# A change to a kernel

A Trainium2 kernel in raw Bass for eight cores. Each change is traced through the code before it is run; then its result is given, and at the end why.

## The inputs

From the reference program:

~~~python
kernel_name = 'mk_decoder_preln_d1_seqx_r4_973a48'
~~~

The reference program's inputs, by name, type and shape, before any split over the cores:

~~~text
x: float32 [8, 512, 256]
ctx_1024: float32 [8, 512, 256]
L0_attn_W_in: float32 [768, 256]
L0_attn_W_out: float32 [256, 256]
L0_attn_f_w1: float32 [2, 64, 1]
L0_attn_f_b1: float32 [2, 64]
L0_attn_f_w2: float32 [2, 256, 64]
L0_attn_f_b2: float32 [2, 256]
L0_xattn_ifgate_w: float32 [16, 768]
L0_xattn_ifgate_b: float32 [16]
L0_xattn_outnorm_w: float32 [256]
L0_ffn_W1: float32 [1024, 256]
L0_ffn_b1: float32 [1024]
L0_ffn_W2: float32 [256, 1024]
L0_ffn_b2: float32 [256]
~~~

## The kernel

This version passes the check below. Parts that the changes do not touch are left out, as marked.

~~~python
from contextlib import ExitStack
import numpy as np
from concourse import mybir
F32 = mybir.dt.float32
F32R = mybir.dt.float32r
BF16 = mybir.dt.bfloat16
ALU = mybir.AluOpType
ACT = mybir.ActivationFunctionType
AX_X = mybir.AxisListType.X
P = 128
CORES = 8
L, D = 512, 256
NT = L // P
KT = D // P
HALF = L // 2
ORDER, HID = 2, 64
NFFT = 2 * L
FJ = 4
WORKED = (1, 0, 2, 3)
MATS = 12
NS = 2 * FJ
FC = NS * P
LN_EPS = 1e-5
NH, DH = 8, 32
HT = P // DH
# ... lines 26 to 36 left out
ROUND = 1.5 * 2.0**23
# ... lines 38 to 42 left out
EXPONENT_MASKED = (2, 6, 7)
# ... lines 44 to 47 left out
SCORE_BANKS = (0, 1, 4, 5)
VECTOR_SCORES = (0, 1, 6, 7)
SCALAR_SCORES = (2, 3, 4, 5)
# ... lines 51 to 64 left out
def transform_tables():
# ... lines 66 to 73 left out
    fwd = np.stack([m[:, j * P:(j + 1) * P] for m, j in mats], axis=1)
    w = np.full(FJ * P, 2.0 / NFFT)
    w[0] = 1.0 / NFFT
    inv = np.stack([(m * w)[:, j * P:(j + 1) * P].T for m, j in mats], axis=1)
# ... lines 78 to 81 left out
    sums = np.concatenate([hc[:, :HALF], hs[:, HALF:], nyq, 0 * nyq], axis=1)
    hs[:, 0] = 0.0
    diffs = np.concatenate([hc[:, HALF:], hs[:, :HALF]], axis=1)
    tile = lambda a: a.reshape(HALF // P, P, -1).transpose(1, 0, 2)
    t = np.arange(L)
    full_s = np.sin(2 * np.pi / NFFT * np.outer(t, k)).sum(0)
    fsum = full_s[HALF:].reshape(2, P).T
    f = lambda a: np.ascontiguousarray(a, dtype=np.float32)
    return f(fwd), f(inv), f(tile(sums)), f(tile(diffs)), f(fsum)
# ... lines 91 to 114 stand in the diff
        self.eng, self.sem, self.n = eng, sem, 0
    def mark(self, ins):
        self.n += 1
        ins.then_inc(self.sem, 1)
    def then(self, ins):
        self.mark(ins)
        self.eng.wait_ge(self.sem, self.n)
def decoder_layer(nc, t_in, c_in, out):
    main = ExitStack()
    with main:
        def put(stack, name, shape, dt=F32):
            return stack.enter_context(nc.sbuf_tensor(name, shape, dt))
        def sb(name, shape, dt=F32):
            return put(main, name, shape, dt)
        def sem(name):
            return main.enter_context(nc.semaphore(name))
        bank = [main.enter_context(nc.psum_tensor(f"bank{i}", [P, 512], F32)) for i in range(8)]
        res = sb("res", [P, NT, D])
# ... lines 133 to 141 left out
        rounder = sb("rounder", [P, 1])
        ident = sb("ident", [P, P])
        identb = sb("identb", [P, P], BF16)
        ones = sb("ones", [P, P])
        awake = sb("awake", [P, L], BF16)
        onesrow = sb("onesrow", [NH, L])
# ... lines 148 to 159 left out
        w2q = sb("w2q", [P, FT * D], F32R)
        qsum = sb("qsum", [P, 2])
        qden = sb("qden", [P, 2])
# ... lines 163 to 172 stand in the diff
        heads = sb("heads", [P, GV])
        pa = ExitStack()
        fspec = put(pa, "fspec", [P, FC])
# ... lines 176 to 181 stand in the diff
        inv = put(pa, "inv", [P, MATS, P])
        xn_t = put(pa, "xn_t", [P, KT, L])
        xf = put(pa, "xf", [P, 2, KT, 2, P])
        xff = put(pa, "xff", [P, 2, KT, 2, P])
        vg = put(pa, "vg", [P, 2, 2, 2, D])
        vf2 = put(pa, "vf2", [P, 2, 2, D])
        g2 = put(pa, "g2", [P, KT, L])
        eo = put(pa, "eo", [P, 2, 2, D])
        minus = put(pa, "minus", [P, 2, D])
# ... lines 191 to 200 stand in the diff
        xn = put(pw, "xn", [P, NT, D])
        pw.close()
        gm = put(pa, "gm", [P, 4, 2, D])
        prod = put(pa, "prod", [P, 2, 4, D])
        spec = put(pa, "spec", [P, 2, 2, D])
        pa.close()
        pb = ExitStack()
        qn = put(pb, "qn", [P, NT, D])
        q_t = put(pb, "q_t", [P, KT, L])
# ... lines 210 to 239 left out
        x3h = put(pc, "x3h", [P, KT, L], F32R)
        x3l = put(pc, "x3l", [P, KT, L], F32R)
        ff = put(pc, "ff", [P, 4, HALF])
        ffh = put(pc, "ffh", [P, 4, HALF], F32R)
        ffl = put(pc, "ffl", [P, 4, HALF], F32R)
        pc.close()
        own_v, own_p = sem("own_v"), sem("own_p")
        s_ldx = [sem(f"s_ldx{i}") for i in range(2)]
        s_ldf, s_ldsum, s_lddif, s_ldw2, s_win, s_fwd, s_inv, s_wout = (sem(n) for n in (
# ... lines 249 to 255 stand in the diff
        s_midp, s_mid, s_fs, s_fsa, s_fsv, s_filt, s_filta = (sem(n) for n in (
            "s_midp", "s_mid", "s_fs", "s_fsa", "s_fsv", "s_filt", "s_filta"))
        s_var, s_rstd = sem("s_var"), sem("s_rstd")
        s_xn, s_tp, s_xt, s_xtv, s_xf = sem("s_xn"), sem("s_tp"), sem("s_xt"), sem("s_xtv"), sem("s_xf")
        s_vp, s_va, s_vv = sem("s_vp"), sem("s_va"), sem("s_vv")
        s_f, s_m, s_fu, s_specc, s_specs, s_first, s_b = (sem(n) for n in (
            "s_f", "s_m", "s_fu", "s_specc", "s_specs", "s_first", "s_b"))
        s_e1, s_e2 = sem("s_e1"), sem("s_e2")
        s_gm, s_gmp, s_vsum, s_v1 = sem("s_gm"), sem("s_gmp"), sem("s_vsum"), sem("s_v1")
        s_g2p, s_g2 = sem("s_g2p"), sem("s_g2")
        s_minus, s_eo, s_v2, s_v2p, s_op, s_res = (sem(n) for n in ("s_minus", "s_eo", "s_v2", "s_v2p", "s_op", "s_res"))
        s_gathered = sem("s_gathered")
        s_qs, s_qp, s_qr, s_qa, s_qc, s_quant = (sem(n) for n in ("s_qs", "s_qp", "s_qr", "s_qa", "s_qc", "s_quant"))
        s_qn, s_qtp, s_qt, s_qtv, s_gp, s_th = (sem(n) for n in ("s_qn", "s_qtp", "s_qt", "s_qtv", "s_gp", "s_th"))
        s_fabs, s_fexp, s_fln, s_gi, s_lsg, s_rowi, s_rowf = (sem(n) for n in (
            "s_fabs", "s_fexp", "s_fln", "s_gi", "s_lsg", "s_rowi", "s_rowf"))
        s_sc, s_sca, s_scv, s_scm, s_aw, s_awh, s_mx, s_ms, s_split, s_aw0 = (sem(n) for n in (
            "s_sc", "s_sca", "s_scv", "s_scm", "s_aw", "s_awh", "s_mx", "s_ms", "s_split", "s_aw0"))
        s_ek, s_ent, s_en, s_vs, s_st, s_bd, s_ip, s_in = (sem(n) for n in (
            "s_ek", "s_ent", "s_en", "s_vs", "s_st", "s_bd", "s_ip", "s_in"))
        s_dx, s_ed, s_pm, s_pmp, s_pv, s_num, s_numa, s_sq, s_ng = (sem(n) for n in (
            "s_dx", "s_ed", "s_pm", "s_pmp", "s_pv", "s_num", "s_numa", "s_sq", "s_ng"))
        s_rms, s_rln, s_rf, s_rb = sem("s_rms"), sem("s_rln"), sem("s_rf"), sem("s_rb")
        s_x3, s_xp, s_xh, s_xl, s_fp, s_fr, s_flp, s_fl, s_fo, s_ob = (sem(n) for n in (
# ... lines 280 to 286 left out
        def wait_scored(eng, h):
            if h in VECTOR_SCORES:
                eng.wait_ge(s_scv, VECTOR_SCORES.index(h) + 1)
            elif h in POOL_MASKED:
                eng.wait_ge(s_scm, POOL_MASKED.index(h) + 1)
            else:
                eng.wait_ge(s_sca, SCALAR_SCORES.index(h) + 1)
        def weighed(n):
            i, h = n // TWINS, 2 * (n % TWINS)
            two, hs = slice(i * HALF, (i + 1) * HALF), slice(h, h + 2)
# ... lines 297 to 312 stand in the diff
            sp.dma_start(w1n[:].rearrange("p (k n) -> p k n", k=KT),
                         t_in["w1_t"].rearrange("(k p) n -> p k n", p=P)).then_inc(s_w1, 16)
            sp.dma_start(w2n[:].rearrange("p (f n) -> p f n", f=FT),
                         t_in["w2_t"].rearrange("(f p) n -> p f n", p=P)).then_inc(s_w2, 16)
            sp.dma_start(wout[:], t_in["w_out_t"].rearrange("(k p) n -> p k n", p=P)).then_inc(s_wout, 16)
# ... lines 318 to 327 stand in the diff
            sp.dma_start(gain[:], t_in["norm_w"].partition_broadcast(P)).then_inc(s_late, 16)
            sp.dma_start(b2c[:], t_in["b2"].partition_broadcast(P)).then_inc(s_late, 16)
            sp.dma_start(b1c[:], t_in["b1"].rearrange("(f p) -> p f", p=P),
                         allow_slow_non_contiguous=True).then_inc(s_late, 16)
            for i, tiles in enumerate(RESULTS):
                sp.wait_ge(s_ob, i + 1)
                sp.dma_start(out.rearrange("(t p) d -> p t d", p=P)[:, tiles], ob[:, tiles]).then_inc(s_out, 16)
            sp.wait_ge(s_out, 16 * len(RESULTS))
        @block.gpsimd
        def _(pool):
            own = Own(pool, own_p)
            own.then(pool.memset(ident[:], 0.0))
# ... lines 340 to 346 stand in the diff
                pool.tensor_tensor(rstd[:, i, two], var[:, i, two], half[:, 0:len(range(NT)[two])], ALU.pow).then_inc(s_rstd, 1)
            def spectrum(g):
                pool.wait_ge(s_m, g + 1)
                if g >= 2:
                    pool.wait_ge(s_b, g - 1)
                m = prod[:, g % 2]
# ... lines 353 to 368 stand in the diff
            pool.tensor_tensor(gm[:, 2], eo[:, 0], vg[:, 1, 1], ALU.mult).then_inc(s_gmp, 1)
            pool.wait_ge(s_gmp, 1)
            pool.wait_ge(s_gm, 2)
            pool.tensor_tensor(eo[:, 0], gm[:, 0], gm[:, 1], ALU.add).then_inc(s_vsum, 1)
            pool.memset(cv[:, :, :, DH:V1], 1.0)
            for j in range(FJ):
                spectrum(FJ + j)
# ... lines 376 to 379 left out
            pool.tensor_tensor(v2[:, :, to], ypm[:, 1, :, n], g2[:, :, to], ALU.mult).then_inc(s_v2p, 1)
# ... lines 381 to 385 left out
            pool.tensor_scalar(gain1[:], gain[:], 1.0, None, ALU.add).then_inc(s_gain, 1)
            pool.wait_ge(s_gain, 1)
            def masked(h):
                pool.wait_ge(s_sca, SCALAR_SCORES.index(h) + 1)
                pool.tensor_tensor(sc[:, h].rearrange("p (c t) -> p c t", c=NT), sc[:, h].rearrange("p (c t) -> p c t", c=NT),
                                   causal[:].unsqueeze(1).to_broadcast([P, NT, P]), ALU.mult).then_inc(s_scm, 1)
# ... lines 392 to 395 left out
            pool.tensor_tensor(aw2[DH:DH + NH], aw[:].rearrange("h (i c s) -> h i c s", i=2, c=2)[:, :, 0],
                               aw2[0:NH].bitcast(F32), ALU.subtract).then_inc(s_aw0, 1)
# ... lines 398 to 401 left out
            pool.tensor_tensor(msum[:], lf[:], mx[:], ALU.add).then_inc(s_ms, 1)
            pool.wait_ge(s_en, 1)
            pool.wait_ge(s_ms, 1)
            def weighted(c):
                i0 = c * (c + 1) // 2
                w = en[:, i0:i0 + c + 1].unsqueeze(3).to_broadcast([P, c + 1, NH, V1])
                pool.tensor_tensor(vs[:, i0:i0 + c + 1], cv[:, 0:c + 1], w, ALU.mult).then_inc(s_vs, 1)
            def weigh_all(n0, n1):
                for n in range(n0, n1):
                    if n in POOL_DECAYS:
# ... lines 412 to 415 left out
                        pool.tensor_tensor(to, score, decay, ALU.mult).then_inc(s_pmp, 1)
# ... lines 417 to 420 left out
            pool.tensor_scalar(floor[:], en[:, PAIRS + NT - 1:NEN], DEN_EPS, None, ALU.add).then_inc(s_floor, 1)
            def gained(i):
# ... lines 423 to 426 left out
                pool.tensor_tensor(ng[:, two], num[:, two, :, 0:DH], gain1[:].rearrange("p (h e) -> p h e", h=NH).unsqueeze(1)
                                   .to_broadcast([P, 2, NH, DH]), ALU.mult).then_inc(s_ng, 1)
            def residual_bias(i):
                two = slice(2 * i, 2 * i + 2)
                pool.tensor_tensor(rb[:, two], res3[:, two], b2c[:].unsqueeze(1).to_broadcast([P, 2, D]), ALU.add).then_inc(s_rb, 1)
            gained(0)
            weigh_all(7, 8)
            inverse_root(5, 2, slice(0, 2))
# ... lines 435 to 437 left out
                pool.tensor_tensor(ffl[:, n % 4], ff[:, n % 4], ffh[:, n % 4].bitcast(F32), ALU.subtract).then_inc(s_flp, 1)
            inverse_root(6, 2, slice(2, 4))
            residual_bias(0)
# ... lines 441 to 454 stand in the diff
            act.wait_ge(s_mid, 1)
            sines = 3 * HALF
            plus, minus_ = midway[:, 0:1], midway[:, 1:2]
            act.activation(fspec[:, 0:P], bank[0][:, 0:P], ACT.Identity, bias=plus)
            act.activation(fspec[:, P:HALF], bank[0][:, P:HALF], ACT.Identity, bias=minus_)
            act.activation(fspec[:, sines:FC:2], bank[0][:, HALF:L:2], ACT.Identity, bias=plus)
            act.activation(fspec[:, sines + 1:FC:2], bank[0][:, HALF + 1:L:2], ACT.Identity, bias=minus_).then_inc(s_fsa, 1)
            act.wait_ge(s_tp, 1)
            act.activation(xn_t[:, 0], bank[3][:], ACT.Copy).then_inc(s_xt, 1)
            def filter_copy(i, n, banks):
                act.wait_ge(s_filt, n)
                for o, where in enumerate(banks):
                    act.activation(filt[:, o, 2 * i:2 * i + 2], bank[where][:].rearrange("p (n d) -> p n d", d=D),
                                   ACT.Copy).then_inc(s_filta, 1)
# ... lines 469 to 482 stand in the diff
            def second_differences(o):
                for pm in range(2):
                    act.wait_ge((s_b if pm else (s_e1, s_e2)[o]), (o + 1) * FJ if pm else 1)
                    if o == 0:
                        act.activation(minus[:, pm], bank[pm][:, D:2 * D], ACT.Copy).then_inc(s_minus, 1)
                    else:
                        act.activation(minus[:, pm].rearrange("p (k n) -> p k n", k=KT),
                                       bank[4 + pm][:].rearrange("p (k s n) -> p k s n", k=KT, s=2)[:, :, 1],
                                       ACT.Copy).then_inc(s_minus, 1)
            def first_slot(o):
# ... lines 493 to 496 left out
                act.activation(spec[0:1, n % 2], prod[0:1, n % 2, 0:2], ACT.Copy).then_inc(s_first, 1)
# ... lines 498 to 504 left out
            def scale_round(i, wn):
                act.wait_ge(s_qr, i + 1)
                act.activation(wn[:], wn[:], ACT.Copy, bias=ROUND, scale=qrec[:, i:i + 1]).then_inc(s_qa, 1)
            def take_off(i, wn, wq):
                act.wait_ge(s_qc, i + 1)
                act.activation(wq[:], wn[:], ACT.Identity, bias=rounder[:]).then_inc(s_quant, 1)
# ... lines 511 to 515 left out
            for i, t in enumerate(UNFOLDED):
                act.wait_ge(s_gathered, i + 1)
                act.activation(res2[:, t], bank[PROJECTED_BANKS[i]][:, 0:D], ACT.Copy).then_inc(s_res, 1)
            for i in range(2):
                act.wait_ge(s_qtp, 2 * i + 1)
                act.activation(q_t[:, 0, i * HALF:(i + 1) * HALF], bank[(6, 4)[i]][:, i * HALF:(i + 1) * HALF], ACT.Copy).then_inc(s_qt, 1)
# ... lines 522 to 527 left out
            act.activation(fln[:], fexp[:], ACT.Ln, bias=ones[:, 0:1]).then_inc(s_fln, 1)
            def scores(h):
                act.wait_ge(s_sc, h + 1)
                act.activation(sc[:, h], bank[SCORE_BANKS[h % HT]][:], ACT.Copy, scale=float(DH) ** -0.5).then_inc(s_sca, 1)
            scores(2)
            act.wait_ge(s_aw, 1)
            for c in range(2):
                act.activation(aw2[2 * DH * c:2 * DH * c + NH],
                               aw[:].rearrange("h (i c s) -> h i c s", i=2, c=2)[:, :, c], ACT.Copy).then_inc(s_awh, 1)
# ... lines 537 to 554 left out
            act.activation(en[:, 0:PAIRS], bank[2][:, 0:PAIRS * NH].rearrange("p (n r) -> p n r", r=NH), ACT.Copy).then_inc(s_en, 1)
# ... lines 556 to 569 left out
            act.activation(num[:, 0], bank[4][:, 0:HV].rearrange("p (h e) -> p h e", h=NH), ACT.Copy).then_inc(s_numa, 1)
            act.wait_ge(s_numa, 1)
            squares(0, slice(0, 1)).then_inc(s_sq, 1)
            act.wait_ge(s_ent, 2)
            act.activation(en[:, PAIRS:NEN], bank[2][:, PAIRS * NH:NEN * NH].rearrange("p (n r) -> p n r", r=NH),
                           ACT.Copy).then_inc(s_en, 1)
# ... lines 576 to 582 left out
            squares(1, slice(1, 2)).then_inc(s_sq, 1)
# ... lines 584 to 586 left out
            def upper(i):
                two = slice(i * HALF, (i + 1) * HALF)
                for k in range(KT):
                    act.wait_ge(s_xp, 2 * i + k + 1)
                    act.activation(x3h[:, k, two], bank[X3_BANKS[i][k]][:, two], ACT.Copy).then_inc(s_xh, 1)
# ... lines 592 to 594 left out
            squares(3, slice(3, 4)).then_inc(s_sq, 1)
            act.wait_ge(s_late, 64)
            for n in range(FF_STEPS):
# ... lines 598 to 603 left out
                act.activation(ffh[:, n % 4], bank[b][:, 0:HALF], ACT.Relu, bias=b1c[:, f:f + 1])
                if n == 1:
                    guess(1)
                act.activation(ff[:, n % 4], bank[b][:, 0:HALF], ACT.Relu, bias=b1c[:, f:f + 1]).then_inc(s_fr, 1)
        @block.tensor
        def _(pe):
            def stay_awake(n, where):
# ... lines 611 to 630 stand in the diff
                        rows = slice(o * HID, (o + 1) * HID)
# ... lines 632 to 658 stand in the diff
                g, j = o * FJ + n, WORKED[n]
                if g >= 2:
                    pe.wait_ge(s_fu, g - 1)
                for cs in (1, 0) if o else (0, 1):
# ... lines 663 to 665 left out
                    for i, u in enumerate(folds):
                        last = pe.matmul(bank[6 + g % 2][:, cs * D:(cs + 1) * D], fwd[:, matrix(j, cs) + i],
# ... lines 668 to 671 left out
            def backward1(n):
# ... lines 673 to 675 left out
                for cs in range(2) if j < FJ // 2 else (1, 0):
                    pe.wait_ge(s_specs if cs else s_specc, n + 1)
                    for i, u in enumerate(second_folds(j, cs)):
                        last = pe.matmul(bank[part(j, cs)][:, u * D:(u + 1) * D], inv[:, matrix(j, cs) + i],
                                         spec[:, n % 2, cs], start=(n == 0), stop=(n == FJ - 1),
                                         skip_group_check=True)
# ... lines 682 to 684 left out
            def backward2(n):
# ... lines 686 to 688 left out
                for cs in range(2) if j < FJ // 2 else (1, 0):
                    pe.wait_ge(s_specs if cs else s_specc, FJ + n + 1)
                    folds, m = second_folds(j, cs), matrix(j, cs)
                    for k in range(KT):
                        last = pe.matmul(bank[4 + part(j, cs)][:, k * HALF + folds[0] * P:k * HALF + (folds[-1] + 1) * P],
                                         spec[:, n % 2, cs, k * P:(k + 1) * P],
                                         inv[:, m:m + len(folds)].rearrange("p s a -> p (s a)"),
                                         start=(n == 0 and k == 0), stop=(n == FJ - 1), skip_group_check=True)
                    if n == FJ - 1 and part(j, cs) == 0:
# ... lines 698 to 701 left out
                    last = pe.matmul(bank[2 + k][:], win[:, c, 2 * D + k * P:2 * D + (k + 1) * P], xn_t[:, c],
                                     start=(c == 0), stop=(c == KT - 1))
                last.then_inc(s_g2p, 1)
# ... lines 705 to 727 stand in the diff
            def gates(q, c):
                src, w = (q_t, wg) if q else (k_t, wkv)
                for k in range(KT):
                    last = pe.matmul(bank[3][:, c * 2 * NH:(c + 1) * 2 * NH], src[:, k, c * P:(c + 1) * P], w[:, k],
                                     start=False, stop=(q and k == KT - 1),
                                     skip_group_check=True)
# ... lines 734 to 740 stand in the diff
            gates(False, 0)
            forward(1, 0)
            forward(1, 1)
# ... lines 744 to 754 left out
            pe.wait_ge(s_fu, 2 * FJ)
# ... lines 756 to 767 left out
            for i, t in enumerate(UNFOLDED):
                pe.wait_ge(s_qn, i + 1)
                for k in range(KT):
                    last = pe.transpose(bank[(6, 4)[t // 2] + k][:, t * P:(t + 1) * P], qn[:, t, k * P:(k + 1) * P], ident[:])
                    if i >= 2:
                        last.then_inc(s_qtp, 1)
            stay_awake(1, 2)
            for i in range(2):
                pe.wait_ge(s_qt, i + 1)
                pe.wait_ge(s_qtv, i + 1)
# ... lines 778 to 807 stand in the diff
                    pe.wait_ge(s_ed, n - 2)
                if n == 0:
                    pe.wait_ge(s_aw0, 1)
                    pe.wait_ge(s_split, 2)
                for e in range(2):
# ... lines 813 to 821 stand in the diff
                for n in range(n0, n1):
                    last = pe.transpose(bank[2][:, n * NH:(n + 1) * NH], ek[:, n], ident[0:NH, 0:NH])
                last.then_inc(s_ent, 1)
# ... lines 825 to 856 left out
            pe.wait_ge(s_cast, 32)
# ... lines 858 to 865 left out
            pe.wait_ge(s_sca, len(SCALAR_SCORES))
            pe.wait_ge(s_scv, len(VECTOR_SCORES))
# ... lines 868 to 932 left out
            for n in range(FF_STEPS - FF_AHEAD, FF_STEPS):
                project(n)
        @block.vector
# ... lines 936 to 949 stand in the diff
                    last = dve.bn_aggr(mv[:, i, t], stats[:, i, t])
                own.mark(last)
            def variances(i, tiles):
                dve.tensor_scalar(var[:, i, tiles], mv[:, i, tiles, 1], LN_EPS, None, ALU.add).then_inc(s_var, 1)
            def token_stats(i, src, tiles):
                for t in range(tiles.start, tiles.stop):
                    last = dve.bn_stats(stats[:, i, t], src[:, t])
                own.mark(last)
                aggregate(i, tiles)
                dve.wait_ge(own_v, own.n)
                variances(i, tiles)
            def normalise(n, i, src, dst, done, two):
                dve.wait_ge(s_rstd, n)
# ... lines 963 to 971 stand in the diff
            for i in range(2):
                dve.wait_ge(s_ldx[i], 16)
# ... lines 974 to 981 stand in the diff
            dve.wait_ge(s_xt, 1)
            for pm, op in enumerate((ALU.add, ALU.subtract)):
                dve.tensor_tensor(xf[:, pm, :, 0], xn_t[:, :, 0:P], xn_t[:, :, L - 1:L - 1 - P:-1], op)
                dve.tensor_tensor(xf[:, pm, :, 1], xn_t[:, :, HALF - 1:P - 1:-1], xn_t[:, :, HALF:HALF + P], op).then_inc(s_xf, 1)
# ... lines 986 to 1009 stand in the diff
                dve.wait_ge(s_f, g + 1)
                if g >= 2:
                    dve.wait_ge(s_specc, g - 1)
                if o == 0 and n == 0:
                    dve.wait_ge(s_filta, 2 * ORDER)
                if o == 0 and j == 0:
                    dve.wait_ge(s_fixed, 1)
                if o == 0 and n == FJ // 2:
                    dve.wait_ge(s_biased, 2 * ORDER)
# ... lines 1019 to 1023 left out
                dve.tensor_tensor(m[:, 0:2], both, filt[:, o, j:j + FJ + 1:FJ], ALU.mult).then_inc(s_m, 1)
                dve.tensor_tensor(m[:, 2], xs, filt[:, o, j], ALU.mult)
                dve.tensor_tensor(m[:, 3], xc, filt[:, o, FJ + j], ALU.mult).then_inc(s_fu, 1)
# ... lines 1027 to 1029 left out
                dve.tensor_tensor(spec[:, g % 2, 1], m[:, 2], m[:, 3], ALU.add).then_inc(s_specs, 1)
# ... lines 1031 to 1034 left out
            def clip(i, wn):
                dve.wait_ge(s_qa, i + 1)
                dve.tensor_scalar(wn[:], wn[:], ROUND + 1.0, ROUND - 1.0, ALU.min, ALU.max).then_inc(s_qc, 1)
# ... lines 1038 to 1040 left out
            def unfold_tokens(pm):
                dve.wait_ge(s_minus, pm + 1)
                unfold(bank[pm][:, 0:D], minus[:, pm], eo[:, pm, 0], eo[:, pm, 1])
            def unfold_channels(pm, far):
                n = slice(HALF - 1, P - 1, -1) if far else slice(0, P)
                dve.tensor_tensor(eo[:, pm, :, n], bank[4 + pm][:].rearrange("p (k s n) -> p k s n", k=KT, s=2)[:, :, 0],
                                  minus[:, pm].rearrange("p (k n) -> p k n", k=KT),
                                  ALU.subtract if far else ALU.add).then_inc(s_eo, 1)
            def joined(t):
                n = conv_tokens(t)
                own.mark(dve.tensor_tensor(ypm[:, t // 2, :, n], eo[:, 0, :, n], eo[:, 1, :, n], ALU.add if t < 2 else ALU.subtract))
            def gated(t):
                n, to = conv_tokens(t), gated_tokens(t)
                dve.tensor_tensor(v2[:, :, to], ypm[:, t // 2, :, n], g2[:, :, to], ALU.mult).then_inc(s_v2, 1)
# ... lines 1055 to 1067 stand in the diff
            own.then(dve.tensor_tensor(gm[:, 3], eo[:, 1], vg[:, 0, 1], ALU.mult))
            dve.wait_ge(s_gmp, 1)
            own.then(dve.tensor_tensor(eo[:, 1], gm[:, 2], gm[:, 3], ALU.add))
# ... lines 1071 to 1088 left out
            dve.wait_ge(own_v, own.n)
# ... lines 1090 to 1094 left out
            dve.wait_ge(own_v, own.n - 1)
            gated(0)
            dve.wait_ge(own_v, own.n)
# ... lines 1098 to 1107 left out
            dve.wait_ge(own_v, own.n)
# ... lines 1109 to 1112 left out
            dve.wait_ge(own_v, own.n)
# ... lines 1114 to 1117 left out
            for i in range(2):
                dve.wait_ge(s_qtp, 2 * i + 2)
                dve.tensor_copy(q_t[:, 1, i * HALF:(i + 1) * HALF], bank[(7, 5)[i]][:, i * HALF:(i + 1) * HALF]).then_inc(s_qtv, 1)
            clip(1, w2n)
            def scores(h):
                dve.wait_ge(s_sc, h + 1)
                dve.scalar_tensor_tensor(sc[:, h].rearrange("p (c t) -> p c t", c=NT),
                                         bank[SCORE_BANKS[h % HT]][:].rearrange("p (c t) -> p c t", c=NT), float(DH) ** -0.5,
                                         causal[:].unsqueeze(1).to_broadcast([P, NT, P]), ALU.mult, ALU.mult).then_inc(s_scv, 1)
# ... lines 1127 to 1262 left out
def kernel(x, ctx_1024, L0_attn_W_in, L0_attn_W_out, L0_attn_f_w1, L0_attn_f_b1, L0_attn_f_w2, L0_attn_f_b2,
# ... lines 1264 to 1270 left out
    f_w2b = np.stack([np.concatenate([w2[0], b2[0], rest]), np.concatenate([b2[1], rest, w2[1]])])
# ... lines 1272 to 1279 left out
    dram = lambda name, a, kind="ExternalInput": nc.dram_tensor(name, a.shape, mybir.dt.from_np(a.dtype), kind=kind).ap()
    t_in = {n: dram(f"in_{n}_dram", a) for n, a in per_core[0].items()}
    c_in = {n: dram(f"table_{n}_dram", a) for n, a in consts.items()}
# ... lines 1283 to 1288 left out
~~~

## The check

Each version is built for the chip and then run in the instruction-level simulator with its race detector on. The run must end, and the outputs must be finite and agree with the reference within bounds. A version can fail by a data race, a semaphore race, a deadlock, NaN or inf, wrong values, a read of memory that it has not written, or a refusal by the build. The simulator fills memory that was never written with NaN and refuses most reads of bytes that still belong to an earlier tile. The race detector takes semaphore waits and drains, with what follows from them, as order. Queue order serves between TensorE's matmuls and transposes, except in the row-tile case below; on another engine it does not order a compute instruction's write after an earlier compute instruction's read, whatever the distance. It also counts as data races, when nothing orders them, two engines on one PSUM bank and 32-partition quadrant, reads included; two matmuls from different row tiles of one tiling mode into one bank and quadrant; and two Pool instructions in which different Q7 cores both read or both write the same 16 partitions, the cores being counted from each operand's start partition. A wait on an engine's compute instruction covers its earlier compute instructions. Most reads of SBUF or PSUM bytes last written under another tensor's name are refused, padding included.

## Change 1, to the kernel above

~~~diff
--- before.py
+++ after.py
@@ -91,24 +91,20 @@
 def tables():
     fwd, inv, sums, diffs, fsum = transform_tables()
     line = np.linspace(0.0, 1.0, L, dtype=np.float32)
-    time = np.zeros((P, 11), np.float32)
+    moments = np.ones((2, FJ, P), np.float32)
     for i in range(2):
         m = np.arange(i * P, (i + 1) * P)
-        time[:, 2 * i] = line[m]
-        time[:, 2 * i + 1] = line[np.minimum(L - m, L - 1)]
-    time[:, 4] = line[HALF]
-    time[1:, 5], time[1:, 6] = 1.0, -1.0
-    time[0, 7:11] = 1.0, -1.0, 1.0, 0.0
+        moments[0, 2 * i], moments[0, 2 * i + 1] = line[m], line[np.where(m, L - m, HALF)]
     s, t = np.arange(P)[:, None], np.arange(P)[None, :]
     mask = np.tile(np.where(s <= t, 0.0, NEG), (1, 2)).astype(np.float32)
     causal = (s <= t).astype(np.float32)
     head = np.arange(P)[:, None] // DH == np.arange(GV)[None, :] // V1
     heads = (head / np.sqrt(DH)).astype(np.float32)
-    pick = np.zeros((P, NH, 2, P), np.float32)
+    pick = np.zeros((P, NH, 2), np.float32)
     for h in range(NH):
         for c in range(2):
             pick[2 * DH * c + h, h, c], pick[2 * DH * c + DH + h, h, c] = 1.0, 1.0
-    return {"fwd": fwd, "inv": inv, "sums": sums, "diffs": diffs, "fsum": fsum, "time": time,
+    return {"fwd": fwd, "inv": inv, "sums": sums, "diffs": diffs, "fsum": fsum, "moments": moments,
             "mask": mask, "causal": causal, "heads": heads, "pick": pick}
 class Own:
     def __init__(self, eng, sem):
@@ -163,10 +159,9 @@
         qrec = sb("qrec", [P, 2])
         ctx = sb("ctx", [P, NT, D])
         k_t = sb("k_t", [P, KT, L])
-        k_z = sb("k_z", [P, HT, KT, L])
         cv = sb("cv", [P, NT, NH, V1])
         mx2 = sb("mx2", [P, L], F32R)
-        pick = sb("pick", [P, NH, 2, P], F32R)
+        pick = sb("pick", [P, NH, 2], F32R)
         aw2 = sb("aw2", [P, 2, P], F32R)
         mask = sb("mask", [P, HALF], BF16)
         causal = sb("causal", [P, P])
@@ -176,6 +171,7 @@
         fw2 = put(pa, "fw2", [P, D])
         fb2 = put(pa, "fb2", [P, ORDER, D])
         fb0 = put(pa, "fb0", [1, ORDER, D])
+        fbrow = put(pa, "fbrow", [1, ORDER, D])
         fsum = put(pa, "fsum", [P, 2])
         filt = put(pa, "filt", [P, ORDER, NS, D])
         fwd = put(pa, "fwd", [P, MATS, P])
@@ -191,10 +187,11 @@
         ypm = vf2
         v2 = put(pa, "v2", [P, KT, L])
         pw = ExitStack()
-        time = put(pw, "time", [P, 11])
+        sign = put(pw, "sign", [P, 6])
+        moments = put(pw, "moments", [2, FJ, P])
         midway = put(pw, "midway", [P, 2])
-        fwb = put(pw, "fwb", [P, 2, P])
-        feat = put(pw, "feat", [P, 5, P])
+        fwb = put(pw, "fwb", [2, P])
+        feat = put(pw, "feat", [P, FJ, P])
         fold = put(pw, "fold", [P, 2, 2, P])
         sums = put(pw, "sums", [P, 2, L + 2])
         diffs = put(pw, "diffs", [P, 2, L])
@@ -249,7 +246,7 @@
             "s_ldf", "s_ldsum", "s_lddif", "s_ldw2", "s_win", "s_fwd", "s_inv", "s_wout"))
         s_ctx, s_keys, s_gate, s_w1, s_w2, s_late, s_causal, s_cast, s_out = (sem(n) for n in (
             "s_ctx", "s_keys", "s_gate", "s_w1", "s_w2", "s_late", "s_causal", "s_cast", "s_out"))
-        s_awake, s_ident, s_kzero = (sem(n) for n in ("s_awake", "s_ident", "s_kzero"))
+        s_awake, s_ident, s_sign, s_fbp, s_fb2 = (sem(n) for n in ("s_awake", "s_ident", "s_sign", "s_fbp", "s_fb2"))
         s_ldb2, s_ldfs, s_fb0, s_fixed, s_biased = (sem(n) for n in ("s_ldb2", "s_ldfs", "s_fb0", "s_fixed", "s_biased"))
         s_wkv, s_gain, s_floor = sem("s_wkv"), sem("s_gain"), sem("s_floor")
         s_feat, s_silu, s_fold = sem("s_feat"), sem("s_silu"), sem("s_fold")
@@ -297,16 +294,10 @@
             return pmat[:, hs, two], sc[:, hs, two], edec[:, hs]
         @block.sync
         def _(sp):
-            sp.dma_start(fwb[:].rearrange("p a n -> p (a n)"), t_in["f_wb"].partition_broadcast(P)).then_inc(s_ldf, 16)
-            sp.dma_start(time[:], c_in["time"]).then_inc(s_ldf, 16)
+            x = t_in["x"].rearrange("(i t p) d -> i p t d", i=2, p=P)
+            sp.dma_start(res[:, 0:2], x[0]).then_inc(s_ldx[0], 16)
             sp.dma_start(sums[:], c_in["sums"]).then_inc(s_ldsum, 16)
-            x = t_in["x"].rearrange("(i t p) d -> i p t d", i=2, p=P)
-            for i in range(2):
-                sp.dma_start(res[:, 2 * i:2 * i + 2], x[i]).then_inc(s_ldx[i], 16)
             sp.dma_start(diffs[:], c_in["diffs"]).then_inc(s_lddif, 16)
-            for o in range(ORDER):
-                rows = slice(o * HID, (o + 1) * HID)
-                sp.dma_start(fw2[rows], t_in["f_w2b"][o, rows]).then_inc(s_ldw2, 16)
             sp.dma_start(win[:], t_in["w_in_t"].rearrange("(k p) n -> p k n", p=P)).then_inc(s_win, 16)
             sp.dma_start(fwd[:], c_in["fwd"]).then_inc(s_fwd, 16)
             sp.dma_start(inv[:], c_in["inv"]).then_inc(s_inv, 16)
@@ -318,10 +309,6 @@
             sp.dma_start(wg[:], t_in["gate_t"].rearrange("(k p) n -> p k n", p=P)).then_inc(s_gate, 16)
             sp.dma_start(gb[:], t_in["gate_b"].unsqueeze(0)).then_inc(s_gate, 16)
             sp.dma_start(k_t[:], t_in["ctx_t"].rearrange("(k p) t -> p k t", p=P)).then_inc(s_keys, 16)
-            sp.wait_ge(s_kzero, 1)
-            for j in range(HT):
-                rows = slice(j * DH, (j + 1) * DH)
-                sp.dma_start(k_z[rows, j], t_in["ctx_t"].rearrange("(k p) t -> p k t", p=P)[rows]).then_inc(s_keys, 16)
             sp.dma_start(ctx[:], t_in["ctx"].rearrange("(t p) d -> p t d", p=P)).then_inc(s_ctx, 16)
             sp.dma_start(causal[:], c_in["causal"]).then_inc(s_causal, 16)
             sp.dma_start(heads[:], c_in["heads"]).then_inc(s_late, 16)
@@ -340,7 +327,14 @@
             pool.affine_select(out=ident[:], in_=ident[:], compare_op=ALU.not_equal, fill=1.0, base=0,
                                pattern=[[-1, P]], channel_multiplier=1).then_inc(s_ident, 1)
             own.then(pool.memset(half[:], -0.5))
-            pool.memset(rounder[:], -ROUND)
+            own.then(pool.memset(sign[:], 0.0))
+            for n, value in enumerate((1.0, -1.0)):
+                own.then(pool.memset(sign[:, n:n + 1], value))
+            own.then(pool.memset(sign[0:1, 0:2], 0.0))
+            for n, value in enumerate((1.0, -1.0, 1.0)):
+                own.mark(pool.memset(sign[0:1, 2 + n:3 + n], value))
+            pool.wait_ge(own_p, own.n)
+            pool.memset(rounder[:], -ROUND).then_inc(s_sign, 1)
             pool.memset(ones[:], 1.0)
             def inverse_root(n, i, two):
                 pool.wait_ge(s_var, n)
@@ -353,16 +347,15 @@
                 pool.tensor_tensor(spec[:, g % 2, 0], m[:, 0], m[:, 1], ALU.subtract).then_inc(s_specc, 1)
             inverse_root(1, 0, slice(0, 2))
             inverse_root(2, 0, slice(2, 4))
-            pool.memset(k_z[:], 0.0).then_inc(s_kzero, 1)
-            pool.dma_start(pick[:], c_in["pick"]).then_inc(s_cast, 16)
-            pool.dma_start(mask[:], c_in["mask"]).then_inc(s_cast, 16)
-            pool.wait_ge(s_ldb2, 32)
+            pool.wait_ge(s_fb2, 1)
             pool.tensor_scalar(fb0[:], fb2[0:1], float(L), None, ALU.mult).then_inc(s_fb0, 1)
             pool.wait_ge(s_fb0, 1)
             pool.wait_ge(s_filta, ORDER)
             pool.tensor_tensor(filt[0:1, :, 0], filt[0:1, :, 0], fb0[:], ALU.add).then_inc(s_fixed, 1)
             for j in range(FJ):
                 spectrum(j)
+            pool.dma_start(pick[:], c_in["pick"]).then_inc(s_cast, 16)
+            pool.dma_start(mask[:], c_in["mask"]).then_inc(s_cast, 16)
             pool.wait_ge(s_gate, 32)
             pool.tensor_tensor(wkv[:], wg[:, KT:2 * KT], wg[:, 2 * KT:3 * KT], ALU.add).then_inc(s_wkv, 1)
             pool.wait_ge(s_gm, 1)
@@ -441,14 +434,21 @@
             residual_bias(1)
         @block.scalar
         def _(act):
+            act.dma_start(fwb[:], t_in["f_wb"].rearrange("(a n) -> a n", a=2)).then_inc(s_ldf, 16)
+            act.dma_start(moments[:], c_in["moments"]).then_inc(s_ldf, 16)
+            act.dma_start(res[:, 2:4], t_in["x"].rearrange("(i t p) d -> i p t d", i=2, p=P)[1]).then_inc(s_ldx[1], 16)
+            act.dma_start(fbrow[:], t_in["f_w2b"].rearrange("o (g r) d -> (o g) r d", r=HID)[1:3, 0].unsqueeze(0)).then_inc(s_ldb2, 16)
             for o in range(ORDER):
-                act.dma_start(fb2[:, o], t_in["f_w2b"][o, HID - o * HID].partition_broadcast(P)).then_inc(s_ldb2, 16)
+                rows = slice(o * HID, (o + 1) * HID)
+                act.dma_start(fw2[rows], t_in["f_w2b"][o, rows]).then_inc(s_ldw2, 16)
             act.dma_start(fsum[:], c_in["fsum"]).then_inc(s_ldfs, 16)
             act.preload_act_table_set("silu_and_others")
-            act.wait_ge(s_feat, 1)
-            act.activation(feat[:, 0:2], feat[:, 0:2], ACT.Silu).then_inc(s_silu, 1)
-            act.wait_ge(s_feat, 2)
-            act.activation(feat[:, 2:5], feat[:, 2:5], ACT.Silu).then_inc(s_silu, 1)
+            for i in range(2):
+                act.wait_ge(s_feat, i + 1)
+                act.activation(feat[:, 2 * i:2 * i + 2], bank[1 + 4 * i][:, 0:HALF].rearrange("p (a n) -> p a n", a=2),
+                               ACT.Silu).then_inc(s_silu, 1)
+            act.wait_ge(s_fbp, 1)
+            act.activation(fb2[:], bank[6][:].rearrange("p (o d) -> p o d", o=ORDER), ACT.Copy).then_inc(s_fb2, 1)
             act.wait_ge(s_midp, 1)
             act.activation(midway[:], bank[2][:, 0:2], ACT.Copy).then_inc(s_mid, 1)
             act.wait_ge(s_fs, 1)
@@ -469,14 +469,17 @@
             def magnitudes(i, wn):
                 act.wait_ge((s_w1, s_w2)[i], 16)
                 act.activation((ob, rb)[i][:].rearrange("p t d -> p (t d)").bitcast(BF16), wn[:], ACT.Abs, accum_out=qsum[:, i:i + 1]).then_inc(s_qs, 1)
-            def values_gate(i, where):
-                act.wait_ge(s_vp, i + 1)
-                act.activation(vg[:, i // 2, 1], bank[where][:].rearrange("p (a d) -> p a d", a=2),
-                               ACT.Copy).then_inc(s_va, 1)
+            def values_copy(pm):
+                act.wait_ge(s_vp, pm + 1)
+                act.activation(vg[:, pm, 0], bank[1 + 2 * pm][:].rearrange("p (a d) -> p a d", a=2), ACT.Copy).then_inc(s_va, 1)
+            def values_gate(pm):
+                act.wait_ge(s_vp, 3 + pm)
+                act.activation(vg[:, pm, 1], bank[4 + pm][:].rearrange("p (a d) -> p a d", a=2), ACT.Copy).then_inc(s_va, 1)
             filter_copy(0, 1, (5, 6))
-            values_gate(0, 0)
-            values_gate(2, 2)
-            filter_copy(2, 2, (4, 5))
+            values_copy(1)
+            filter_copy(2, 3, (4, 5))
+            values_gate(0)
+            values_gate(1)
             def gate_copy(k):
                 act.wait_ge(s_g2p, k + 1)
                 act.activation(g2[:, k], bank[2 + k][:], ACT.Copy).then_inc(s_g2, 1)
@@ -611,20 +614,37 @@
                 for _ in range(n):
                     pe.matmul(bank[where][:], awake[:, 0:P], awake[:], start=True, stop=True)
             pe.wait_ge(s_awake, 1)
-            stay_awake(10, 7)
+            stay_awake(8, 7)
+            pe.wait_ge(s_ldf, 32)
+            for i in range(FJ):
+                last = pe.matmul(bank[1 + 4 * (i // 2)][:, (i % 2) * P:(i % 2 + 1) * P], moments[:, i], fwb[:], start=True, stop=True)
+                if i % 2:
+                    last.then_inc(s_feat, 1)
+            pe.wait_ge(s_ldb2, 16)
+            pe.wait_ge(s_awake, 2)
+            pe.matmul(bank[6][:], onesrow[0:1, 0:P], fbrow[:].rearrange("p o d -> p (o d)"), start=True, stop=True).then_inc(s_fbp, 1)
+            stay_awake(4, 7)
             pe.wait_ge(s_ldsum, 16)
+            pe.wait_ge(s_sign, 1)
             for i in range(2):
                 pe.wait_ge(s_fold, i + 1)
                 last = pe.matmul(bank[0][:], fold[:, 0, i], sums[:, i, 0:L], start=(i == 0), stop=(i == 1))
             last.then_inc(s_fs, 1)
-            pe.matmul(bank[2][:, 0:2], feat[:, 4], time[:, 7:9], start=True, stop=True).then_inc(s_midp, 1)
+            pe.matmul(bank[2][:, 0:2], feat[:, 1], sign[:, 2:4], start=True, stop=True).then_inc(s_midp, 1)
+            pe.wait_ge(s_ident, 1)
+            for t in range(NT):
+                pe.wait_ge(s_xn, t + 1)
+                for k in range(KT):
+                    last = pe.transpose(bank[3 + k][:, t * P:(t + 1) * P], xn[:, t, k * P:(k + 1) * P], ident[:])
+                    if t == NT - 1:
+                        last.then_inc(s_tp, 1)
             pe.wait_ge(s_lddif, 16)
             for i in range(2):
                 pe.matmul(bank[1][:], fold[:, 1, i], diffs[:, i], start=(i == 0), stop=False, skip_group_check=True)
             nyquist = bank[1][:, HALF:HALF + 2]
             for i in range(2):
                 pe.matmul(nyquist, fold[:, 0, i], sums[:, i, L:L + 2], start=False, stop=False, skip_group_check=True)
-            pe.matmul(nyquist, feat[:, 4], time[:, 9:11], start=False, stop=True, skip_group_check=True).then_inc(s_fs, 1)
+            pe.matmul(nyquist, feat[:, 1], sign[:, 4:6], start=False, stop=True, skip_group_check=True).then_inc(s_fs, 1)
             def filters(i, banks):
                 for n in range(2 * i, 2 * i + 2):
                     for o, where in enumerate(banks):
@@ -632,27 +652,23 @@
                         last = pe.matmul(bank[where][:, (n % 2) * D:(n % 2 + 1) * D], fspec[rows, n * P:(n + 1) * P], fw2[rows],
                                          start=True, stop=True, tile_position=(rows.start, 0))
                 last.then_inc(s_filt, 1)
-            pe.wait_ge(s_ident, 1)
-            for t in range(NT):
-                pe.wait_ge(s_xn, t + 1)
-                for k in range(KT):
-                    last = pe.transpose(bank[3 + k][:, t * P:(t + 1) * P], xn[:, t, k * P:(k + 1) * P], ident[:])
-                    if t == NT - 1:
-                        last.then_inc(s_tp, 1)
+            pe.wait_ge(s_fb2, 1)
             pe.wait_ge(s_fsa, 1)
             pe.wait_ge(s_ldw2, 32)
             filters(0, (5, 6))
-            pe.wait_ge(s_win, 16)
-            for i in range(4):
-                pm, gate = i // 2, i % 2 == 0
-                pe.wait_ge(s_xf, i + 1)
-                if i == 1:
-                    pe.wait_ge(s_fsv, 1)
+            filters(3, (2, 7))
+            def projected(pm, gate, where):
+                pe.wait_ge(s_xf, 2 * pm + (1 if gate else 2))
                 for u in range(2):
                     for k in range(KT):
-                        last = pe.matmul(bank[i][:, u * D:(u + 1) * D], (xf if gate else xff)[:, pm, k, u],
+                        last = pe.matmul(bank[where][:, u * D:(u + 1) * D], (xf if gate else xff)[:, pm, k, u],
                                          win[:, k, D:2 * D] if gate else win[:, k, 0:D], start=(k == 0), stop=(k == KT - 1))
                 last.then_inc(s_vp, 1)
+            pe.wait_ge(s_win, 16)
+            pe.wait_ge(s_fsv, 1)
+            pe.wait_ge(s_xt, 1)
+            for pm in range(2):
+                projected(pm, False, 1 + 2 * pm)
             pe.wait_ge(s_filta, 1)
             filters(2, (4, 5))
             def forward(o, n):
@@ -705,23 +721,26 @@
             def magnitude(i, where):
                 pe.wait_ge(s_qs, i + 1)
                 pe.matmul(bank[where][:, 0:2], ones[:], qsum[:, i:i + 1].to_broadcast([P, 2]), start=True, stop=True).then_inc(s_qp, 1)
-            pe.wait_ge(s_va, 2)
-            pe.wait_ge(s_vv, 2)
+            pe.wait_ge(s_va, 1)
+            pe.wait_ge(s_vv, 1)
             pe.wait_ge(s_filta, 2)
             pe.wait_ge(s_fwd, 16)
             forward(0, 0)
+            pe.wait_ge(s_biased, ORDER)
             forward(0, 1)
             filters(1, (2, 3))
             pe.wait_ge(s_filta, 4)
-            filters(3, (4, 5))
+            projected(0, True, 4)
             pe.wait_ge(s_inv, 16)
             backward1(0)
             forward(0, 2)
+            projected(1, True, 5)
             backward1(1)
             forward(0, 3)
             backward1(2)
             backward1(3)
             pe.wait_ge(s_biased, 2 * ORDER)
+            pe.wait_ge(s_va, 3)
             gate2(0)
             gate2(1)
             magnitude(0, 4)
@@ -734,7 +753,7 @@
                 return last
             pe.wait_ge(s_g2, KT)
             pe.wait_ge(s_wkv, 1)
-            pe.wait_ge(s_keys, 16 * (1 + HT))
+            pe.wait_ge(s_keys, 16)
             pe.wait_ge(s_gate, 32)
             pe.matmul(bank[3][:, 0:NT * 2 * NH], onesrow[0:1, 0:P], gb[0:1].unsqueeze(1).to_broadcast([1, NT, 2 * NH]),
                       start=True, stop=False, skip_group_check=True)
@@ -778,30 +797,33 @@
                 for c in range(2 * i, 2 * i + 2):
                     last = gates(True, c)
             last.then_inc(s_gp, 1)
-            def scores(h):
-                if h - HT in VECTOR_SCORES:
-                    pe.wait_ge(s_scv, VECTOR_SCORES.index(h - HT) + 1)
-                elif h >= HT:
-                    pe.wait_ge(s_sca, SCALAR_SCORES.index(h - HT) + 1)
+            def scores(*pair):
+                for h in pair:
+                    if h - HT in VECTOR_SCORES:
+                        pe.wait_ge(s_scv, VECTOR_SCORES.index(h - HT) + 1)
+                    elif h >= HT:
+                        pe.wait_ge(s_sca, SCALAR_SCORES.index(h - HT) + 1)
                 for c in range(NT):
                     t = slice(c * P, (c + 1) * P)
-                    last = pe.matmul(bank[SCORE_BANKS[h % HT]][:, t], k_z[:, h % HT, h // HT, t], q_t[:, h // HT, t],
-                                     start=True, stop=True)
-                last.then_inc(s_sc, 1)
+                    for h in pair:
+                        rows, k = slice(h % HT * DH, (h % HT + 1) * DH), h // HT
+                        last = pe.matmul(bank[SCORE_BANKS[h % HT]][:, t], k_t[rows, k, t], q_t[rows, k, t], start=True, stop=True,
+                                         tile_position=(rows.start, 0))
+                        if c == NT - 1:
+                            last.then_inc(s_sc, 1)
             def rows(src, where):
                 for c in range(NT):
                     last = pe.transpose(bank[where][0:NH, c * P:(c + 1) * P], src[:, c], ident[:])
                 return last
             pe.wait_ge(s_res, NT)
-            for h in range(2):
-                scores(h)
+            scores(0, 1)
             pe.wait_ge(s_gi, 1)
             rows(gi, 6).then_inc(s_rowi, 1)
-            scores(2)
+            scores(2, 3)
             pe.wait_ge(s_lsg, 1)
             rows(lsg, 2).then_inc(s_rowf, 1)
-            for h in range(3, NH):
-                scores(h)
+            scores(4, 5)
+            scores(6, 7)
             def decay(n):
                 i = n // TWINS
                 if n >= 3:
@@ -813,9 +835,9 @@
                     h, out_ = 2 * (n % TWINS) + e, bank[DECAY_BANKS[n]][:, e * HALF:(e + 1) * HALF]
                     if n in EXPONENT_MASKED:
                         pe.matmul(out_, identb[:], mask[:], start=True, stop=False, skip_group_check=True)
-                    pe.matmul(out_, aw2[:, i], pick[:, h].rearrange("p c s -> p (c s)"), start=n not in EXPONENT_MASKED, stop=False,
+                    pe.matmul(out_, aw2[:, i], pick[:, h].unsqueeze(2).to_broadcast([P, 2, P]), start=n not in EXPONENT_MASKED, stop=False,
                               skip_group_check=True)
-                    last = pe.matmul(out_, pick[:, h, 0], mx2[:, i * HALF:(i + 1) * HALF], start=False, stop=True,
+                    last = pe.matmul(out_, pick[:, h, 0:1].to_broadcast([P, P]), mx2[:, i * HALF:(i + 1) * HALF], start=False, stop=True,
                                      skip_group_check=True)
                 last.then_inc(s_dx, 1)
             def remainders(n0, n1):
@@ -936,14 +958,9 @@
         def _(dve):
             own = Own(dve, own_v)
             dve.memset(awake[:], 0.0).then_inc(s_awake, 1)
-            dve.memset(onesrow[:], 1.0)
+            dve.memset(onesrow[:], 1.0).then_inc(s_awake, 1)
             dve.memset(aw2[:].bitcast(F32), 0.0)
             own.then(dve.memset(mx2[:].bitcast(F32), 0.0))
-            dve.wait_ge(s_ldf, 32)
-            for i in range(5):
-                last = dve.scalar_tensor_tensor(feat[:, i], fwb[:, 0], time[:, i:i + 1], fwb[:, 1], ALU.mult, ALU.add)
-                if i in (1, 4):
-                    last.then_inc(s_feat, 1)
             def aggregate(i, tiles):
                 dve.wait_ge(own_v, own.n)
                 for t in range(NT)[tiles]:
@@ -963,9 +980,10 @@
                 for t in range(NT)[two]:
                     dve.tensor_scalar(dst[:, t], src[:, t], mv[:, i, t, 0:1], rstd[:, i, t:t + 1],
                                       ALU.subtract, ALU.mult).then_inc(done, 1)
+            dve.wait_ge(s_sign, 1)
             dve.wait_ge(s_silu, 1)
-            dve.scalar_tensor_tensor(fold[:, 0, 0], feat[:, 1], time[:, 5:6], feat[:, 0], ALU.mult, ALU.add)
-            dve.scalar_tensor_tensor(fold[:, 1, 0], feat[:, 1], time[:, 6:7], feat[:, 0], ALU.mult, ALU.add).then_inc(s_fold, 1)
+            dve.scalar_tensor_tensor(fold[:, 0, 0], feat[:, 1], sign[:, 0:1], feat[:, 0], ALU.mult, ALU.add)
+            dve.scalar_tensor_tensor(fold[:, 1, 0], feat[:, 1], sign[:, 1:2], feat[:, 0], ALU.mult, ALU.add).then_inc(s_fold, 1)
             dve.wait_ge(s_silu, 2)
             dve.tensor_tensor(fold[:, 0, 1], feat[:, 2], feat[:, 3], ALU.add)
             dve.tensor_tensor(fold[:, 1, 1], feat[:, 2], feat[:, 3], ALU.subtract).then_inc(s_fold, 1)
@@ -974,8 +992,6 @@
                 token_stats(0, res, slice(2 * i, 2 * i + 2))
             for i in range(2):
                 normalise(1 + i, 0, res, xn, s_xn, slice(2 * i, 2 * i + 2))
-            dve.wait_ge(s_fs, 2)
-            dve.tensor_copy(fspec[:, HALF:3 * HALF], bank[1][:]).then_inc(s_fsv, 1)
             dve.wait_ge(s_tp, 2)
             dve.tensor_copy(xn_t[:, 1], bank[4][:]).then_inc(s_xtv, 1)
             dve.wait_ge(s_xtv, 1)
@@ -986,24 +1002,22 @@
                 dve.wait_ge(s_xf, 2 * pm + 1)
                 dve.tensor_tensor(xff[:, pm, :, 0], xf[:, pm, :, 0], xf[:, pm, :, 1], ALU.add)
                 dve.tensor_tensor(xff[:, pm, :, 1], xf[:, pm, :, 0], xf[:, pm, :, 1], ALU.subtract).then_inc(s_xf, 1)
-            def values_copy(i):
-                dve.wait_ge(s_vp, i + 1)
-                dve.tensor_copy(vg[:, i // 2, 0], bank[i][:].rearrange("p (a d) -> p a d", a=2)).then_inc(s_vv, 1)
-            values_copy(1)
-            values_copy(3)
+                if pm == 0:
+                    dve.wait_ge(s_fs, 2)
+                    dve.tensor_copy(fspec[:, HALF:3 * HALF], bank[1][:]).then_inc(s_fsv, 1)
             def biased_cosines():
-                dve.wait_ge(s_ldb2, 16 * ORDER)
-                dve.wait_ge(s_filt, 3)
+                dve.wait_ge(s_filt, 4)
                 for o in range(ORDER):
                     dve.tensor_tensor(filt[:, o, 2:4], bank[2 + o][:].rearrange("p (n d) -> p n d", d=D),
                                       fb2[:, o:o + 1].to_broadcast([P, 2, D]), ALU.add).then_inc(s_biased, 1)
             def biased_sines():
                 dve.wait_ge(s_ldfs, 16)
-                dve.wait_ge(s_filt, 4)
+                dve.wait_ge(s_fb2, 1)
+                dve.wait_ge(s_filt, 2)
                 for o in range(ORDER):
                     for n in range(2):
                         last = dve.scalar_tensor_tensor(filt[:, o, FJ + 2 + n], fb2[:, o], fsum[:, n:n + 1],
-                                                        bank[4 + o][:, n * D:(n + 1) * D], ALU.mult, ALU.add)
+                                                        bank[2 + 5 * o][:, n * D:(n + 1) * D], ALU.mult, ALU.add)
                     last.then_inc(s_biased, 1)
             def products(o, n):
                 g, j = o * FJ + n, WORKED[n]
@@ -1055,13 +1069,16 @@
             def fold_again(pm):
                 dve.tensor_tensor(vf2[:, pm, 0], eo[:, pm, 0], eo[:, pm, 1], ALU.add)
                 dve.tensor_tensor(vf2[:, pm, 1], eo[:, pm, 0], eo[:, pm, 1], ALU.subtract).then_inc(s_v1, 1)
+            biased_sines()
+            dve.wait_ge(s_vp, 1)
+            dve.tensor_copy(vg[:, 0, 0], bank[1][:].rearrange("p (a d) -> p a d", a=2)).then_inc(s_vv, 1)
             products(0, 0)
+            biased_cosines()
             products(0, 1)
-            biased_cosines()
-            biased_sines()
             products(0, 2)
             products(0, 3)
             unfold_tokens(0)
+            dve.wait_ge(s_va, 1 + ORDER)
             dve.tensor_tensor(gm[:, 0], eo[:, 0], vg[:, 0, 1], ALU.mult).then_inc(s_gm, 1)
             unfold_tokens(1)
             dve.tensor_tensor(gm[:, 1], eo[:, 1], vg[:, 1, 1], ALU.mult).then_inc(s_gm, 1)
~~~

### Trace

1. Hunks in order.
 - `tables`: `time` becomes `moments` [2,4,128]; `pick` shrinks to [P,NH,2].
 - Buffers: `k_z` goes, `pick` shrinks, `fbrow` enters `pa`; `sign`, `moments`, `fwb` [2,P] and `feat` with 4 slots are in `pw`.
 - Semaphores: `s_kzero` goes; `s_sign`, `s_fbp`, `s_fb2` enter.
 - Sync: the loads of `fwb`, `time`, `res[:,2:4]`, `fw2` and `k_z` leave.
 - Pool: `sign` memsets; `s_fb2` replaces `s_ldb2`; the `pick` and `mask` DMAs move later.
 - Scalar: new loads, Silu from banks 1 and 5, `fb2` from bank 6, a new copy order.
 - Tensor: matmuls for the features and `fb2`, filters in order 0,3,2,1, projections into banks 1,3,4,5, row-tiled scores, broadcast `pick`.
 - Vector: no feature arithmetic, moved `fspec` copy, moved bias additions.

2. Features. `moments[:, i]` [2,128] against `fwb` [2,128] gives line·w + b, [128,128]. Trip 0 writes bank 1 columns 0:128; trip 1 writes 128:256 and raises `s_feat` to 1; trip 3 ends bank 5 and raises it to 2. Silu reads banks 1 and 5 at `i+1`. Both loads are complete at `pe.wait_ge(s_ldf, 32)`. `feat` has no other writer.

3. Does dropping the fifth feature change values? For i=0, m=0 the time is now `line[HALF]`; elsewhere it is `line[L-m]`. Row 0 of `feat[:,1]` is the midpoint. `sign` row 0 is 0,0,1,-1,1,0; other rows are 1,-1,0,0,0,0. Fold columns 0 and 1 drop row 0, as old columns 5 and 6 did; columns 2:6 pick only row 0, as old 7:11 did. The values are the same.

4. Are the overlapping `sign` memsets ordered? The first four writes use `own.then`. The last three touch separate columns; `pool.wait_ge(own_p, own.n)` precedes the memset that raises `s_sign`. All start at partition 0, so the core mapping agrees. PE and DVE both wait for `s_sign`.

5. `fbrow`: groups (o g) are w2[0], b2[0]+rest, b2[1]+rest, w2[1]; `[1:3, 0]` selects both biases, [1,2,256] after `unsqueeze`. PE waits `s_ldb2` 16 and `s_awake` 2, the latter for `onesrow`. Bank 6 is copied under `s_fbp`. Pool, PE and `biased_sines` wait `s_fb2`; `biased_cosines` runs later on DVE. The removed 32-count waits have replacements in all printed readers.

6. Front end. PE: fold matmuls in bank 0, midpoint in bank 2, transposes in 3 and 4, differences in bank 1. Bank 1 was read by Silu; `s_fold` 2 follows `s_silu` 2. DVE needs `s_tp` 2 before `s_fs` 2, and PE issues in that order. No wait circle appears.

7. Filters. `s_filt` counts: filters 0→1, 3→2, 2→3, 1→4. Readers wait 1 (banks 5,6), 2 (banks 2,7 by `bank[2 + 5 * o]`), 3 (banks 4,5), 4 (banks 2,3); all match. Source columns 0:256 and 768:1024 come from ACT under `s_fsa`; 256:768 from DVE under `s_fsv`, waited before filters 2 and 1.

8. Could row tiles meet in one bank? Bank 5 takes tile 0 in filters 0 and tile 64 in filters 2. `s_filta` 1 means that ACT has copied bank 5, which orders them. Bank 7 held `stay_awake` output. The later `s_fs` increment covers it, ACT waits that, and PE waits `s_fsa`. Bank 6 is freed by `s_fb2`, bank 2 by `s_fsa`.

9. Projections. DVE raises `s_xf` to 2pm+1 for `xf` and 2pm+2 for `xff`, as `projected` waits. Value outputs use banks 1 and 3: `s_vp` 1, 2. DVE copies bank 1, ACT bank 3. `forward(0, 0)` waits `s_va` 1, `s_vv` 1 and `s_filta` 2, covering `vg` and bank 6. Before `forward(0, 1)` enters bank 7, `s_biased` 2 closes both sine readers, and it also frees bank 2 for filters 1. Bank 3 is free at `s_va` 1.

10. Gates go to banks 4 and 5 after `s_filta` 4; `s_vp` becomes 3 and 4. ACT raises `s_va` to 2 and 3. `dve.wait_ge(s_va, 1 + ORDER)` covers DVE, then Pool through `s_gm`; PE waits 3 before `magnitude(0, 4)`. `gate2` on banks 2 and 3 follows `s_biased` 4.

11. Can DVE and PE lock up? DVE: sines, copy, `products(0,0)` (needs `s_f` 1, `s_filta` 4), cosines (`s_filt` 4). PE reaches filters 1 having needed only `s_biased` 2 and the copies. ACT needs `s_vp` 2 and `s_filt` 3, both issued before `forward(0,0)`. `products(0,2)` waits `s_biased` 4 for its own writes. This clears.

12. Overlays. `gm`, `prod`, `spec` take 20480 bytes over `pw`. The first write to `prod` waits `s_f` 1, after PE's last reads of sums, diffs, `xn`, `moments` and `sign`; ACT's `midway` reads finished under `s_fsa`. `fbrow` shifts the later part of `pa` by 2 KiB against `pb`, whose members are partly left out, so that overlay is not settled here. Total space falls by 16 KiB for `k_z` and about 8 KiB for `pick`.

13. Scores. Head h uses `k_t[rows]` and `q_t[rows]`, 32 rows at 0, 32, 64, 96, matching `tile_position`. `k_z` had zeros elsewhere, so the product agrees. A pair writes different banks: 0/1, then 4/5, and head h+4 returns to the same bank with the same row tile. Banks 4 and 5 are freed by `s_qt`, `s_qtv`; banks 0 and 1 sit behind `s_res`, as far as printed. Are the `s_sc` increments in order across tiles? The Trainium skill's page "TensorE: Matmul & The Clock Gate" states that MATMULs start and end in program order, so h precedes h+1.

14. Pair waits. `scores(6, 7)` now waits `s_sca` 2 before head 6, where 1 sufficed. ACT's second score copy follows `s_aw` in the printed order. If DVE read head 6 before making `aw`, the engines would block each other. DVE's order there is left out. The printed lines show no such read.

15. `pick`: every copy along the old last axis was equal, so step-0 views give the same sums. The moving view has 256 elements, as `out_` has; the stationary view is [128,128]. `s_cast` 32 stands before decay. The remaining question is legality of a step-0 F32R stationary operand. The Trainium skill's same page allows column steps from -1,023 to 1,024 for fast loading, which includes 0, and FP32 inputs do not use it.

16. Weighing. No printed line gives a fault. The riskiest new access is filters 1 writing bank 2 and `forward(0, 1)` writing bank 7 after DVE's sine reads; `pe.wait_ge(s_biased, ORDER)` closes both. The residual risks are the unseen DVE order around head 6 and the `pb` overlay. The forecast is that the version will pass.

Verdict before the run: it passes the check (chance of passing: 79 in 100).

### Result

The version passed the check. It also gave the right result on a Trainium2 chip.

## Why change 1 passed

A near version failed with a data race:

~~~text
RaceCondition: Single-core race (core 0)
READ(onesrow) without proper synchronization with prior op WRITE(onesrow) which is DVE instruction #2, but this READ is only synchronized with DVE instructions through #1.
Prior Instruction I-1052 : DVE Memset out=[dt.float32@onesrow_set:[[512, 8], [1, 512]]] mode=Const constant=1065353216 
Current Instruction I-435 :  PE Matmult wait:S[s_ldb2]>=16 out=[dt.float32@bank6_set:[[512, 128], [1, 512]]] in=[dt.float32@fbrow_set:[[512, 1], [1, 512]], dt.float32@onesrow_set:[[512, 1], [1, 128]]] start_tensor_calc=True stop_tensor_calc=True tile_size=(32, 128) tile_position=(0, 0)  update:S[s_fbp]++1
~~~

From that version to this one:

~~~diff
--- before.py
+++ after.py
@@ -622,4 +622,5 @@
                     last.then_inc(s_feat, 1)
             pe.wait_ge(s_ldb2, 16)
+            pe.wait_ge(s_awake, 2)
             pe.matmul(bank[6][:], onesrow[0:1, 0:P], fbrow[:].rearrange("p o d -> p (o d)"), start=True, stop=True).then_inc(s_fbp, 1)
             stay_awake(4, 7)
@@ -958,5 +959,5 @@
             own = Own(dve, own_v)
             dve.memset(awake[:], 0.0).then_inc(s_awake, 1)
-            dve.memset(onesrow[:], 1.0)
+            dve.memset(onesrow[:], 1.0).then_inc(s_awake, 1)
             dve.memset(aw2[:].bitcast(F32), 0.0)
             own.then(dve.memset(mx2[:].bitcast(F32), 0.0))
~~~

The easiest place to break was the new bias broadcast, `pe.matmul(bank[6][:], onesrow[0:1, 0:P], fbrow...)`. It makes PE read `onesrow` much earlier than the gate-bias matmul, its previous printed reader.

The bytes come from `dve.memset(onesrow[:], 1.0)`, the second DVE instruction. The opening `pe.wait_ge(s_awake, 1)` covers only the first, the memset of `awake`. `s_ldf` and `s_ldb2` count DMAs that ScalarE issues before any wait, so neither orders PE after DVE.

The near version lacked the second increment and wait. Its message names exactly this pair: the read of `onesrow` was synchronized only through DVE instruction #1, while the write was #2. In this version the memset of `onesrow` raises `s_awake` to 2, and `pe.wait_ge(s_awake, 2)` stands directly before the matmul.

In the kernel before the change, PE passed later DVE counts such as `pe.wait_ge(s_fold, i + 1)` and `s_xn` before the gate-bias matmul read `onesrow`. A wait on an engine's compute instruction covers its earlier compute instructions, so the memset was covered there. That rule comes from the check's text, and the message confirms how it is counted. The overview skill page likewise says that engines run in parallel and synchronize only through semaphores.

The trace in hindsight. The forecast was right. Step 5 decided it: it ties `s_awake` 2 to `onesrow` before the bank 6 matmul. Step 16, however, ranks the bank 2 and bank 7 reuse as riskiest and not this read. Step 12 left the `pb` overlay open, step 13 qualified banks 0 and 1 with "as far as printed", and step 14 rested on the left-out DVE order around head 6; the check's pass settles these for this version. Step 15 inferred that the step-0 F32R stationary operand is legal; the build accepted it, and the chip run also gave the right result.

To carry over. When a change adds an earlier cross-engine read of a constant, count which of the producer's instructions the reader's semaphore value covers; a wait that covers the memset before it does not cover the constant's own memset.
